# Filler matmuls on the Tensor engine around the round boundaries, and a re-spaced side-row schedule for the two max rounds

A Trainium2 kernel in raw Bass, reviewed for correctness before it was run.

## The reference

~~~python
import numpy as np
import jax
import jax.numpy as jnp
def _softmax(x, axis=-1):
    return jax.nn.softmax(x, axis=axis)
def _gelu(x):
    return jax.nn.gelu(x, approximate=True)
def _silu(x):
    return jax.nn.silu(x)
def _sigmoid(x):
    return jax.nn.sigmoid(x)
def _layernorm(x, axis=-1, eps=1e-05):
    m = jnp.mean(x, axis=axis, keepdims=True)
    v = jnp.var(x, axis=axis, keepdims=True)
    return (x - m) / jnp.sqrt(v + eps)
def _scatter_add(tgt, idx, src, axis=0):
    return tgt.at[idx].add(src)
def _segment_sum(src, seg, n):
    return jax.ops.segment_sum(src, seg, n)
kernel_name = 'mk_gnn_preln_d2_gnn_r8_b67702'
def setup_inputs(seed: int=0):
    np.random.seed(seed)
    _w = jnp.asarray
    def _rec_inputs():
        import jax
        import jax.numpy as jnp
        _gk = jax.random.key(seed)
        x = -0.0001006 + 1 * jax.random.normal(jax.random.fold_in(_gk, 1), (12500, 96), jnp.float32)
        src = jax.random.randint(jax.random.fold_in(_gk, 2), (200000,), 0, 12500, jnp.int32)
        dst = jax.random.randint(jax.random.fold_in(_gk, 3), (200000,), 0, 12500, jnp.int32)
        _o = jnp.argsort(dst, stable=True)
        src = src[_o]
        dst = dst[_o]
        edge_attr_32 = 0.000196303 + 1.00016 * jax.random.normal(jax.random.fold_in(_gk, 12), (200000, 32), jnp.float32)
        return (x, src, dst, edge_attr_32)
    x, src, dst, edge_attr_32 = _rec_inputs()
    def _L0_gnn_setup():
        import jax, jax.numpy as jnp
        import numpy as np
        N_NODES = 6250
        N_EDGES = 100000
        D_FEAT = 96
        L = 0.5
        key = jax.random.key(seed)
        k1, k2, k3 = jax.random.split(key, 3)
        h = jax.random.normal(k1, (N_NODES, D_FEAT), dtype=jnp.float32)
        src = jax.random.randint(k2, (N_EDGES,), 0, N_NODES, dtype=jnp.int64)
        dst = jax.random.randint(k3, (N_EDGES,), 0, N_NODES, dtype=jnp.int64)
        return {'h': h, 'src': src, 'dst': dst}
    _L0_gnn_all = _L0_gnn_setup()
    _L0_gnn_in = {k: v for k, v in _L0_gnn_all.items() if k in ()}
    del _L0_gnn_all
    def _L1_gnn_setup():
        import jax, jax.numpy as jnp
        import numpy as np
        N, E = (6250, 100000)
        DIN = DOUT = 96
        DE = 32
        def _egnn_conv(x, src, dst, edge_attr, W_msg, W_edge, W_root, b):
            msg = x[src] @ W_msg + edge_attr @ W_edge
            agg = jax.ops.segment_max(msg, dst, num_segments=x.shape[0])
            agg = jnp.where(jnp.isneginf(agg), 0.0, agg)
            return agg + x @ W_root + b
        key = jax.random.key(seed)
        ks = jax.random.split(key, 10)
        rn = lambda k, sh, sc: jax.random.normal(k, sh, jnp.float32) * sc
        return {'X': rn(ks[0], (N, DIN), 1.0), 'edge_index': jax.random.randint(ks[1], (2, E), 0, N, jnp.int32), 'edge_attr': rn(ks[2], (E, DE), 1.0), 'W1_msg': rn(ks[3], (DIN, DOUT), DIN ** (-0.5)), 'W1_edge': rn(ks[4], (DE, DOUT), DE ** (-0.5)), 'W1_root': rn(ks[5], (DIN, DOUT), DIN ** (-0.5)), 'b1': jnp.zeros((DOUT,), jnp.float32), 'W2_msg': rn(ks[6], (DOUT, DOUT), DOUT ** (-0.5)), 'W2_edge': rn(ks[7], (DE, DOUT), DE ** (-0.5)), 'W2_root': rn(ks[8], (DOUT, DOUT), DOUT ** (-0.5)), 'b2': jnp.zeros((DOUT,), jnp.float32)}
    _L1_gnn_all = _L1_gnn_setup()
    _L1_gnn_in = {k: v for k, v in _L1_gnn_all.items() if k in ('W1_msg', 'W1_edge', 'W1_root', 'b1', 'W2_msg', 'W2_edge', 'W2_root', 'b2')}
    del _L1_gnn_all
    return {'x': x, 'src': src, 'dst': dst, 'edge_attr_32': edge_attr_32, 'L1_gnn_W1_msg': _L1_gnn_in['W1_msg'], 'L1_gnn_W1_edge': _L1_gnn_in['W1_edge'], 'L1_gnn_W1_root': _L1_gnn_in['W1_root'], 'L1_gnn_b1': _L1_gnn_in['b1'], 'L1_gnn_W2_msg': _L1_gnn_in['W2_msg'], 'L1_gnn_W2_edge': _L1_gnn_in['W2_edge'], 'L1_gnn_W2_root': _L1_gnn_in['W2_root'], 'L1_gnn_b2': _L1_gnn_in['b2']}
def reference(x, src, dst, edge_attr_32, L1_gnn_W1_msg, L1_gnn_W1_edge, L1_gnn_W1_root, L1_gnn_b1, L1_gnn_W2_msg, L1_gnn_W2_edge, L1_gnn_W2_root, L1_gnn_b2):
    import jax
    import jax.numpy as jnp
    def _L0_gnn_ref(h, src, dst):
        import jax, jax.numpy as jnp
        import numpy as np
        N_NODES = 6250
        N_EDGES = 100000
        D_FEAT = 96
        L = 0.5
        N = h.shape[0]
        deg = jax.ops.segment_sum(jnp.ones_like(dst, dtype=h.dtype), dst, num_segments=N)
        inv_deg = (1.0 / jnp.maximum(deg, 1.0))[:, None]
        def mean_agg(x):
            msg_sum = jax.ops.segment_sum(x[src], dst, num_segments=N)
            return msg_sum * inv_deg
        neigh1 = mean_agg(h)
        neigh2 = mean_agg(neigh1)
        return L * neigh1 + (1.0 - L) * neigh2
    def _L1_gnn_ref(X, edge_index, edge_attr, W1_msg, W1_edge, W1_root, b1, W2_msg, W2_edge, W2_root, b2):
        import jax, jax.numpy as jnp
        import numpy as np
        N, E = (6250, 100000)
        DIN = DOUT = 96
        DE = 32
        def _egnn_conv(x, src, dst, edge_attr, W_msg, W_edge, W_root, b):
            msg = x[src] @ W_msg + edge_attr @ W_edge
            agg = jax.ops.segment_max(msg, dst, num_segments=x.shape[0])
            agg = jnp.where(jnp.isneginf(agg), 0.0, agg)
            return agg + x @ W_root + b
        src, dst = (edge_index[0], edge_index[1])
        c1 = jax.nn.leaky_relu(_egnn_conv(X, src, dst, edge_attr, W1_msg, W1_edge, W1_root, b1))
        c2 = jax.nn.leaky_relu(_egnn_conv(c1, src, dst, edge_attr, W2_msg, W2_edge, W2_root, b2))
        return c2
    edge_index = jnp.stack([src, dst])
    h = jnp.maximum(_layernorm(x, axis=-1), 0.0)
    x = x + _L0_gnn_ref(h, src, dst)
    h = jnp.maximum(_layernorm(x, axis=-1), 0.0)
    x = x + _L1_gnn_ref(h, edge_index, edge_attr_32, L1_gnn_W1_msg, L1_gnn_W1_edge, L1_gnn_W1_root, L1_gnn_b1, L1_gnn_W2_msg, L1_gnn_W2_edge, L1_gnn_W2_root, L1_gnn_b2)
    return x
_drawn_inputs = setup_inputs
def setup_inputs(seed=0):
    import zlib
    import numpy as np
    out = dict(_drawn_inputs(seed))
    spreads = {'L1_gnn_b1': (0.0, 0.308), 'L1_gnn_b2': (0.0, 0.31)}
    factors = {}
    for name, (base, spread) in spreads.items():
        noise = np.random.default_rng([zlib.crc32(name.encode()), seed]).standard_normal(out[name].shape)
        drawn = base * np.exp(spread * noise) if base else spread * noise
        out[name] = jnp.asarray(drawn.astype(out[name].dtype))
    for name, factor in factors.items():
        out[name] = (out[name] * factor).astype(out[name].dtype)
    return out
~~~

## The kernel before

This version passed the check below.

Parts that the change does not touch are left out, as marked.

~~~python
from contextlib import ExitStack
import numpy as np
import concourse.bass as bass
from concourse import mybir
F32 = mybir.dt.float32
BF16 = mybir.dt.bfloat16
I32 = mybir.dt.int32
U32 = mybir.dt.uint32
U8 = mybir.dt.uint8
ALU = mybir.AluOpType
ACT = mybir.ActivationFunctionType
AXIS = mybir.AxisListType
P = 128
N, D = 12500, 96
E, DE = 200000, 32
GRP = 4
GROUPS = -(-E // (P * GRP))
COLS = GROUPS * GRP
SLOTS = P * COLS
RING = 8
UNIT = 4
HOTS = 4
SCANS = 4
BLOCK = 32
PAIR = 18
PLAN = {r: {0: (50, 48, 8), 1: (44, 48, 8)} for r in (0, 1)} | {r: {0: (53, 56, 7), 1: (62, 64, 6)} for r in (2, 3)}
SWEEPS = -(-GROUPS // RING)
LAST = GROUPS - (SWEEPS - 1) * RING
W = GRP * P
WHOLE = E // P
REST = E - P * WHOLE
SIDES = {r: {e: list(range(first, first + step * n, step)) for e, (first, step, n) in PLAN[r].items()} for r in PLAN}
ASIDE = {r: {g: (e, b) for e in SIDES[r] for b, g in enumerate(SIDES[r][e])} for r in PLAN}
LISTS = {(0, 0): 32, (1, 0): 32, (0, 1): 64, (1, 1): 64, (2, 0): 96, (3, 0): 96, (2, 1): 112, (3, 1): 112}
ENDING = 32 + len(SIDES[0][0])
TILES = -(-N // P)
LEFT = N - (TILES - 1) * P
CHUNK = 7
CHUNKS = TILES // CHUNK
NPAD = P * TILES
X = D + 2
WIDE = NPAD + P
BIG = float(np.finfo(np.float32).max)
EPS = 1e-5
SLOPE = 0.01
ROUNDS = 4
ARENA = 10112
BANK = 512
PREP_START = 3
PREP_ALL = 21
PREP_MAX = 25
assert CHUNK * CHUNKS == TILES and CHUNKS % 2 == 0 and RING == 2 * UNIT and UNIT < LAST < RING
assert GRP * (GROUPS - 1) < WHOLE and REST > 0
assert all(2 <= g % RING and RING <= g < GROUPS - 1 for r in ASIDE for g in ASIDE[r])
assert all(len(ASIDE[r]) == sum(map(len, SIDES[r].values())) for r in ASIDE) and ENDING < 64 and len(SIDES[2][0]) <= 16
assert 6 * COLS <= TILES * D and N < NPAD
def known(q):
    return isinstance(q, int)
def after(q, n):
    return q >= n if known(q) else True
def pipeline(engine, body, lag):
    first = 2 + lag + (2 + lag) % 2
    pairs = (CHUNKS - first - 1) // 2
    for k in range(first):
        body(k, k % 2)
    with engine.Fori(0, pairs) as i:
        for s in range(2):
            body(i * 2 + (first + s), s)
    for k in range(first + 2 * pairs, CHUNKS + lag):
        body(k, k % 2)
def has(k, lag):
    return 0 <= k - lag < CHUNKS if known(k) else True
def gnn(nc, x, srcs, order, cur, prev, nxt, cur_r, prev_r, eat, wm1, we1, wr1, b1, wm2, we2, wr2, b2, out):
    with ExitStack() as ctx:
        def sb(name, shape, dt=F32):
            return ctx.enter_context(nc.sbuf_tensor(name, shape, dt))
        def sem(name):
            return ctx.enter_context(nc.semaphore(name))
        def sems(name, of, slots=0):
            one = (lambda n: [sem(f"{n}_slot{s}") for s in range(slots)]) if slots else sem
            return {k: one(f"{name}_{k}") for k in of}
        flags = nc.dram_tensor("flags", (SLOTS,), F32).ap()
        tables = [nc.dram_tensor(f"table{r}", (NPAD, D), F32).ap() for r in range(ROUNDS)]
# ... lines 84 to 103 left out
        def carve(at, shape, dt=F32, parts=P):
# ... lines 105 to 107 left out
            v = v if dt == F32 else v.bitcast(dt)
            names = "abcd"[:len(shape) - 1]
            if len(names) > 1:
                v = v.rearrange(f"p ({' '.join(names)}) -> p {' '.join(names)}",
                                **{c: m for c, m in zip(names, shape[1:])})
# ... lines 113 to 129 left out
        h_turned_sb = sb("h_turned_sb", [D + 1, P])
        scale = sb("scale", [P, TILES])
        rel_c = sb("rel_c", [P, 2, CHUNK])
        node_rel = sb("node_rel", [P, TILES])
        tile_at = sb("tile_at", [P, TILES])
        stats = sb("stats", [P, 2, CHUNK, 6])
        mv = sb("mv", [P, 2, CHUNK, 2])
        std = sb("std", [P, 2, CHUNK])
        rstd = sb("rstd", [P, 2, CHUNK])
        nbias = sb("nbias", [P, 2, CHUNK])
        eps = sb("eps", [P, 1])
        ident = sb("ident", [P, P])
        ident_b = sb("ident_b", [P, P], BF16)
        upto_b = sb("upto_b", [P, P], BF16)
        ones_b = sb("ones_b", [P, 1], BF16)
        iota_1 = sb("iota_1", [P, P])
        iota_b = sb("iota_b", [P, P], BF16)
        wcat = sb("wcat", [D + 1, 2, 2 * D])
        we = sb("we", [P, 2, D])
        ps = ctx.enter_context(nc.psum_tensor("ps", [P, 8 * BANK], F32))
        WIN, ROWS, RUNT, COUNT = 0, 2 * BANK, 6 * BANK, 2 * BANK
        IDS = 4 * BANK
        ids = ps[:, IDS:IDS + P]
        TRANS, PROD = 2 * BANK, 4 * BANK
        SPREAD = {0: (4 * BANK, 6 * BANK), 1: (6 * BANK, 6 * BANK), 2: (6 * BANK, 6 * BANK), 3: (4 * BANK, 6 * BANK)}
        TURN, PART = 5 * BANK, 5 * BANK + 256
        TURNED = {r: ((0, 2 * BANK) if r in (0, 3) else (0, 0)) for r in range(ROUNDS)}
        PE_LAG = {0: 2, 1: 0, 2: 0, 3: 2}
        LAG_SPREAD = {0: 1, 1: 0, 2: 0, 3: 1}
        LAG_PROD = {1: 2, 2: 2}
        LAGS = {0: 1, 1: 3, 2: 3, 3: 1}
        POOL_HOTS = {0: 3, 1: 7, 2: 5, 3: 4}
        rounds, sums, maxima, projected = range(ROUNDS), (0, 1), (2, 3), (1, 2)
        s_dst, s_next, s_src, s_w = sem("dst_in"), sem("next_dst_in"), sem("src_in"), sem("weights_in")
        s_row, flag_row, s_flags = sem("dst_rows_in"), sem("flag_row_steps"), sem("flags_stored")
        s_x = sems("x_in", range(CHUNKS // 2))
        const, xpad = sem("constants_made"), sem("x_padding_made")
        pool_go, dve_go = sem("pool_goes_on"), sem("dve_goes_on")
        prep, dveinit, cleared = sem("prep_steps"), sem("dve_init"), sem("comp_cleared")
        ranked = sem("ranks_in_psum")
        tail_in = sem("tail_rows_landed")
        side_in = {(r, e): [sem(f"side_rows_landed_{r}_{e}_batch{k}") for k in range(GRP)] for r in (0, 1, 2) for e in PLAN[r]}
        side_in |= {(3, e): side_in[2, e] for e in PLAN[3]}
        s_lists = sem("side_lists_in")
        landed = [sem(f"rows_landed_slot{k}") for k in range(RING)]
        fe_in = sems("flags_and_edge_features_in", maxima, 2)
        ids_ready, ids_placed = sem("node_ids_in_rows"), sem("column_numbers_in_psum")
        hot_ready, picked = sems("onehots_ready", rounds), sems("window_ready", rounds)
        folded = sems("window_in_comp", rounds)
        tile_ready, counted = sem("tile_onehots_ready"), sem("segments_counted")
        count_steps = sem("count_steps")
        rows_ps, scanned = sems("rows_in_psum", maxima), sems("scanned", maxima)
        runT_ps, runT_sb = sems("running_transposed", maxima), sems("running_in_sbuf", maxima)
        wins = sems("windows_copied", rounds)
        win_ps, win_sb = sems("windows_transposed", rounds), sems("windows_in_sbuf", rounds)
        spread_1h, spread_ps = sems("spread_onehots_of_pool", rounds), sems("nodes_in_psum", rounds)
        spread_1h_dve = sems("spread_onehots_of_dve", [r for r in rounds if POOL_HOTS[r] < CHUNK])
        rel_ready, stepA = sems("node_rel_ready", rounds), sems("node_steps", rounds)
        stats_done, aggr_done, std_done = (sems(n, (0, 1)) for n in ("stats_done", "aggr_done", "std_done"))
        rstd_done, nbias_done, normed = (sems(n, (0, 1)) for n in ("rstd_done", "nbias_done", "normed"))
        ht_ps, ht_sb = sems("transposed", projected), sems("transposes_copied", projected)
        prod = sems("products_ready", projected)
        h_staged, h_ps, h_sb = sem("h_tiles_staged"), sem("h_tiles_transposed"), sem("h_transposes_in_sbuf")
        act_go = sem("act_goes_on")
        root_ps, root_sb = sem("root_tiles_in_psum"), sem("root_tiles_in_sbuf")
        out_sb = sems("table_rows_ready", projected)
        tstored = sems("table_stored", rounds, 2)
        out_stored = sem("output_stored")
        STEPS = {0: 4, 1: 2, 2: 2, 3: 3}
        READ = {0: 3, 1: 1, 2: 1, 3: 1}
        def table_view(t, q):
            return t[bass.ds(q * (CHUNK * P), CHUNK * P), :].rearrange("(t p) d -> p t d", p=P)
        def chunk(buffer, q):
            return buffer[:, bass.ds(q * (CHUNK * D), CHUNK * D)].rearrange("p (t d) -> p t d", t=CHUNK)
        def came(r, slot):
            return 16 * sum(min(WHOLE - g * GRP, GRP) for k in range(r) for g in range(slot, GROUPS, RING) if g not in ASIDE[k])
        def sweeps(engine, r, body):
            marked = sorted({g // RING for g in ASIDE[r]})
            def passed(i):
                return {seat: sum(g // RING < i and g % RING == seat for g in ASIDE[r]) for seat in range(RING)}
            body(0, RING, passed(0), {})
            next_to = 1
            for at in marked + [SWEEPS - 1]:
                if next_to < at:
                    with engine.Fori(next_to, at) as i:
                        body(i, RING, passed(at), {})
                if at >= next_to:
                    body(at, RING if at < SWEEPS - 1 else LAST, passed(at), {g % RING: ASIDE[r][g] for g in ASIDE[r] if g // RING == at})
                next_to = at + 1
        def side_rows(engine, r, e, b, h):
            k, p0 = h * BLOCK // P, h * BLOCK % P
            at = LISTS[r, e] + b
            for p, byte in enumerate(numbers(engine.engine, low[at:at + 1, h * BLOCK:(h + 1) * BLOCK], (N - 1) * (4 * D)), p0):
                engine.dma_start(side[p:p + 1, e, k, 0:D].bitcast(U8), row_of(r, byte)).then_inc(side_in[r, e][k], 16)
        def tail_rows(engine, r):
            first = GRP * (GROUPS - 1)
            for p0 in range(0, REST, BLOCK):
                at = (WHOLE - first) * P + p0
                for p, byte in enumerate(numbers(engine.engine, low[ENDING:ENDING + 1, at:at + BLOCK], (N - 1) * (4 * D)), p0):
                    engine.dma_start(tail[p:p + 1, 0, 0:D].bitcast(U8), row_of(r, byte)).then_inc(tail_in, 16)
        def row_of(r, byte):
            return table_bytes[r][bass.ds(byte, 4 * D)].rearrange("(a n) -> a n", a=1)
        def side_sums(engine, r, e):
            for s in range(2):
                engine.wait_ge(tstored[r][s], 16 * (CHUNKS // 2))
            engine.wait_ge(prep, PREP_ALL)
            for b, g in enumerate(SIDES[r][e]):
                if b:
                    engine.wait_ge(picked[r], SIDES[r][e][b - 1] + 1)
                for h in range(W // BLOCK):
                    side_rows(engine, r, e, b, h)
# ... lines 241 to 248 left out
        def _(sp):
# ... lines 250 to 258 left out
            for q in range(CHUNKS):
                sp.wait_ge(normed[0], q + 1)
                sp.dma_start(table_view(tables[0], q), hbuf[:, q % 2]).then_inc(tstored[0][q % 2], 16)
                if q % 2 == 0 and 3 + q // 2 < CHUNKS // 2:
                    load_x(3 + q // 2)
                elif q == 1:
# ... lines 265 to 268 left out
            for r, e in ((0, 0), (0, 1), (2, 0), (2, 1)):
                for b, g in enumerate(SIDES[r][e]):
                    at = LISTS[r, e] + b
                    sp.dma_start(low[at:at + 1, 0:W], order[g:g + 1, :]).then_inc(s_lists, 16)
            sp.dma_start(low[ENDING:ENDING + 1, 0:W], order[GROUPS - 1:GROUPS, :]).then_inc(s_lists, 16)
            def store_table(r):
                with sp.Fori(0, CHUNKS // 2) as i:
# ... lines 276 to 281 left out
            def load_units(r):
# ... lines 283 to 294 left out
                t = 2
                for b, g in enumerate(SIDES[r][0]):
                    first = t
                    if b:
                        first = SIDES[r][0][b - 1] // UNIT + 1
                        while t < first:
                            unit(t // 2, t % 2, UNIT)
                            t += 1
                        sp.wait_ge(rows_ps[r], SIDES[r][0][b - 1] + 1)
                    for t in range(first, g // UNIT):
                        unit(t // 2, t % 2, UNIT)
                        share = g // UNIT - first
                        for h in range((t - first) * (W // BLOCK) // share, (t - first + 1) * (W // BLOCK) // share):
                            side_rows(sp, r, 0, b, h)
                    if b == 0:
# ... lines 310 to 335 left out
        def _(pool):
            pool.memset(ident[:], 0.0).then_inc(const, 1)
            pool.memset(ident_b[:], 0.0).then_inc(const, 1)
            pool.memset(upto_b[:], 1.0).then_inc(const, 1)
# ... lines 340 to 349 left out
            for to, w, step, first in ((iota_1, P, 1, 1), (iota_b, P, 1, 0), (tile_at, TILES, P, 0)):
                pool.iota(to[:], pattern=[[step, w]], base=first, channel_multiplier=0,
                          allow_small_or_imprecise_dtypes=True).then_inc(const, 1)
            pool.memset(comp[:], 0.0).then_inc(cleared, 1)
            pool.wait_ge(s_src, 16)
# ... lines 355 to 386 left out
        def _(act):
# ... lines 388 to 413 left out
            for r in range(ROUNDS):
                def copy_running(g, slot):
# ... lines 416 to 418 left out
                    act.copy(runT[:, slot % SCANS].rearrange("p k d -> p (k d)"),
                             ps[:, RUNT + slot % 2 * BANK:RUNT + slot % 2 * BANK + GRP * D]).then_inc(runT_sb[r], 1)
                def own_part(i, j):
                    past = (r - 2) * TILES + i * 2
                    if j == 4 or j == 6:
# ... lines 424 to 428 left out
                        at = bass.ds(i * (2 * D) + (j - 4) // 2 * D, D)
                        act.copy(root[:, at], ps[:, PART:PART + D]).then_inc(root_sb, 1)
                    if j == 2 or j == 4:
                        t = past + (j - 2) // 2
                        act.wait_ge(h_ps, t + 1)
                        act.copy(h_turned_sb[0:D, :], ps[0:D, TURN:TURN + P]).then_inc(h_sb, 1)
                    if j == 0 or j == 2:
                        t = past + j // 2
# ... lines 437 to 449 left out
                def fetch_pair(g, ahead):
                    b = sum(at <= g - 2 for at in SIDES[r][1])
                    if b == len(SIDES[r][1]):
                        return None
                    first = (SIDES[r][1][b - 1] + 3 if b else 2) // 2 * 2
                    if g < first:
                        return None
                    at = (g - first) // 2 * PAIR
                    if g == first and b:
                        act.wait_ge(rows_ps[r], SIDES[r][1][b - 1] + 1)
                    if at >= W:
                        return None
# ... lines 462 to 465 left out
                    for q in range(g % 2 * PAIR // 2, min(n, (g % 2 + 1) * PAIR // 2)):
                        k, p = (at + q) // P, (at + q) % P
                        act.dma_start(side[p:p + 1, 1, k, 0:D].bitcast(U8), row_of(r, ahead[q])).then_inc(side_in[r, 1][k], 16)
                    return ahead
                if r:
# ... lines 471 to 480 left out
                else:
                    for i in range(SWEEPS):
                        extract(i, RING if i < SWEEPS - 1 else LAST)
                    copy_running(GROUPS - 1, LAST - 1)
                if r == 0:
                    act.wait_ge(count_steps, 4)
# ... lines 487 to 491 left out
                def windows_of(k, s, starts):
                    w = X if r == 0 else D
                    if after(k, 2):
                        act.wait_ge(win_ps[r], k - 1)
                    for j, at in enumerate(starts):
                        act.copy(win_f[0:w, s, j, :], comp[0:w, bass.ds(at, P)]).then_inc(wins[r], 1)
                def stage_rel(k, s):
# ... lines 499 to 503 left out
                def nodes(k, s):
                    if known(k) and k == 0:
                        if r:
                            stage_rel(0, 0)
                        first = starts_of(0)
                        act.wait_ge(folded[r], COLS)
                        windows_of(0, 0, first)
                        if ahead == 2:
                            windows_of(1, 1, starts_of(1))
                    if not known(k) or k + ahead < CHUNKS:
                        coming = starts_of(k + ahead)
                    if has(k, 0):
# ... lines 516 to 518 left out
                        w = X if r == 0 else D
                        act.copy(win_c[:, s, :, 0:w], ps[:, TURNED[r][s]:TURNED[r][s] + CHUNK * P].rearrange("p (t c) -> p t c", c=P)[:, :, 0:w]
                                 ).then_inc(win_sb[r], 1)
                    if r in projected and has(k, LAG_PROD[r] + 1):
                        q, qs = k - LAG_PROD[r] - 1, (s + LAG_PROD[r] + 1) % 2
                        act.wait_ge(prod[r], q + 1)
                        if after(q, 2):
                            act.wait_ge(tstored[r + 1][qs], (q - qs) * 8)
                        pv = ps[:, PROD:PROD + CHUNK * P].rearrange("p (t c) -> p t c", c=P)
                        act.copy(nout[:, qs], pv[:, :, 0:D]).then_inc(out_sb[r], 1)
                    if r == 1 and has(k, 1):
                        deviation(1, k - 1, 1 - s)
                    if not known(k) or k + 1 < CHUNKS:
                        if r:
                            stage_rel(k + 1, 1 - s)
                    if not known(k) or k + ahead < CHUNKS:
                        windows_of(k + ahead, (s + ahead) % 2, coming)
                    if r == 1 and has(k, 1):
                        norm(1, k - 1, 1 - s)
                pipeline(act, nodes, LAGS[r])
        @block.tensor
        def _(pe):
            pe.wait_ge(const, 11)
            pe.wait_ge(prep, PREP_START)
            for a in range(0, COLS, BANK):
                b = min(a + BANK, COLS)
                pe.matmul(ps[:, a:b], upto_b[:, :], start_b[:, a:b], start=True, stop=True)
            for a in range(0, COLS, BANK):
                b = min(a + BANK, COLS)
                m = pe.matmul(ps[0:1, 4 * BANK + a:4 * BANK + b], ones_b[:, :], start_b[:, a:b], start=True, stop=True)
            m.then_inc(ranked, 1)
            for r in range(ROUNDS):
                def gathered(g, i, j, seen, here):
                    if j in here:
                        e, b = here[j]
                        for k in range(GRP):
                            pe.wait_ge(side_in[r, e][k], (b + 1 + (len(SIDES[2][e]) if r == 3 else 0)) * (P * 16))
                        return [side[:, e, k] for k in range(GRP)]
                    got = [rows[:, j, k] for k in range(GRP)]
                    held = GRP
                    if known(g) and g == GROUPS - 1:
                        pe.wait_ge(tail_in, (r + 1) * (16 * REST))
                        held = WHOLE - g * GRP
                        got[held:] = [tail[:, k] for k in range(GRP - held)]
                    pe.wait_ge(landed[j], (i - seen.get(j, 0)) * (16 * GRP) + (16 * held + came(r, j)))
                    return got
                def sum_windows(i, n, seen, here):
                    w = X if r == 0 else D
                    for j in range(n):
                        g = i * RING + j
                        pe.wait_ge(hot_ready[r], g + 1)
                        if r == 0:
                            pe.wait_ge(ids_ready, g + 1)
                        got = gathered(g, i, j, seen, here)
                        if after(g, 2):
                            pe.wait_ge(folded[r], g * GRP - GRP)
                        at = WIN + j % 2 * BANK
                        for k in range(GRP):
                            m = pe.matmul(ps[0:w, at + k * P:at + (k + 1) * P], got[k][:, 0:w], hot[:, j % HOTS, k, :],
                                          start=True, stop=True)
                        m.then_inc(picked[r], 1)
                        if r == 0:
                            pe.wait_ge(tile_ready, g + 1)
                            last = known(g) and g == GROUPS - 1
                            pe.matmul(ps[0:1, COUNT:COUNT + GRP * TILES], ones_b[:, :],
                                      tile_hot[:, j % HOTS].rearrange("p k t -> p (k t)"),
                                      start=(known(g) and g == 0), stop=last, skip_group_check=True).then_inc(counted, 1)
                def rows_of(i, g, slot, seen, here):
                    u, q = slot // UNIT, slot % UNIT
                    if q == 0:
                        pe.wait_ge(fe_in[r][u], i * 32 + 32)
                    got = gathered(g, i, slot, seen, here)
                    if after(g, 2):
                        pe.wait_ge(scanned[r], g - 1)
                    at = ROWS + slot % 2 * BANK
                    pe.matmul(ps[0:D, at:at + W], we[D:P, r - 2, :], fe[D:P, u, q * W:(q + 1) * W], start=True, stop=False)
                    for k in range(GRP):
                        m = pe.matmul(ps[0:D, at + k * P:at + (k + 1) * P], got[k][:, 0:D], ident[:, :],
                                      start=False, stop=(k == GRP - 1))
                    m.then_inc(rows_ps[r], 1)
                def back(g, slot):
                    pe.wait_ge(scanned[r], g + 1)
                    if after(g, 2):
                        pe.wait_ge(runT_sb[r], g - 1)
                    for k in range(GRP):
                        at = RUNT + slot % 2 * BANK + k * D
                        m = pe.transpose(ps[:, at:at + D], run[:, slot % SCANS, k * P:(k + 1) * P], ident[0:D, 0:D])
                    m.then_inc(runT_ps[r], 1)
                def pick(g, slot):
# ... lines 608 to 611 left out
                    for k in range(GRP):
                        at = WIN + slot % 2 * BANK + k * P
                        m = pe.matmul(ps[0:D, at:at + P], runT[:, slot % SCANS, k, :], hot[:, slot % HOTS, k, :],
                                      start=True, stop=True)
                    m.then_inc(picked[r], 1)
                def own_part(i, j):
                    past = (r - 2) * TILES + i * 2
                    if j == 3 or j == 5:
                        t = past + (j - 3) // 2
                        pe.wait_ge(h_sb, t + 1)
                        if j == 5 or not known(i) or past:
                            pe.wait_ge(root_sb, t)
                        pe.matmul(ps[:, PART:PART + D], h_turned_sb[:, :], wcat[:, r - 2, D:2 * D],
                                  start=True, stop=True).then_inc(root_ps, 1)
                    if j == 1 or j == 3:
                        t = past + (j - 1) // 2
                        pe.wait_ge(h_staged, t + 1)
                        if j == 1 and (not known(i) or past):
                            pe.wait_ge(root_sb, t)
                        pe.transpose(ps[0:D, TURN:TURN + P], h_tile[:, :], ident[:, :]).then_inc(h_ps, 1)
                def max_windows(i, n, seen, here):
                    for j in range(n):
                        g = i * RING + j
                        rows_of(i, g, j, seen, here)
                        own_part(i, j)
                        if after(g, 1):
                            back(g - 1, j - 1)
                        if after(g, 2):
                            pick(g - 2, j - 2)
                if r in sums:
                    pe.wait_ge(prep, PREP_ALL)
                    sweeps(pe, r, sum_windows)
                else:
                    if r == 2:
                        pe.wait_ge(s_w, 16 * 8)
                    sweeps(pe, r, max_windows)
                    back(GROUPS - 1, LAST - 1)
                    pick(GROUPS - 2, LAST - 2)
                    pick(GROUPS - 1, LAST - 1)
                pe.wait_ge(folded[r], COLS)
                w = X if r == 0 else D
                lag = PE_LAG[r]
                def nodes(k, s):
                    if has(k, 0):
                        pe.wait_ge(wins[r], k * CHUNK + CHUNK)
                        if lag == 0 and after(k, 1):
                            pe.wait_ge(win_sb[r], k)
                        elif lag and after(k, 2):
                            pe.wait_ge(win_sb[r], k - 1)
                        for j in range(CHUNK):
                            at = TURNED[r][s] + j * P
                            m = pe.transpose(ps[:, at:at + w], win_f[0:w, s, j, :], ident[0:w, 0:w])
                        m.then_inc(win_ps[r], 1)
                    if r in projected and has(k, LAG_PROD[r]):
                        q, qs = k - LAG_PROD[r], (s + LAG_PROD[r]) % 2
                        if r == 1:
                            pe.wait_ge(normed[1], q + 1)
                        else:
                            pe.wait_ge(stepA[2], q * STEPS[2] + STEPS[2])
                        if after(q, 1):
                            pe.wait_ge(ht_sb[r], q)
                        for j in range(CHUNK):
                            m = pe.transpose(ps[0:D, TRANS + j * P:TRANS + (j + 1) * P], root[:, (q * CHUNK + j) * D:(q * CHUNK + j + 1) * D], ident[:, :])
                        m.then_inc(ht_ps[r], 1)
                    if has(k, lag):
                        q, qs = k - lag, (s + lag) % 2
                        pe.wait_ge(win_sb[r], q + 1)
                        pe.wait_ge(spread_1h[r], q * POOL_HOTS[r] + POOL_HOTS[r])
                        if r in spread_1h_dve:
                            pe.wait_ge(spread_1h_dve[r], q * (CHUNK - POOL_HOTS[r]) + (CHUNK - POOL_HOTS[r]))
                        if lag and after(q, 2):
                            pe.wait_ge(stepA[r], (q - 2) * STEPS[r] + READ[r])
                        if lag == 0 and after(q, 1):
                            pe.wait_ge(stepA[r], (q - 1) * STEPS[r] + READ[r])
                        at_spread = SPREAD[r][qs]
                        for j in range(CHUNK):
                            m = pe.matmul(ps[:, at_spread + j * P:at_spread + j * P + w], spread_c[:, qs, j, :],
                                          win_c[:, qs, j, 0:w], start=True, stop=True)
                        m.then_inc(spread_ps[r], 1)
                    if r in projected and has(k, LAG_PROD[r]):
                        q, qs = k - LAG_PROD[r], (s + LAG_PROD[r]) % 2
                        pe.wait_ge(ht_sb[r], q + 1)
                        if after(q, 1):
                            pe.wait_ge(out_sb[r], q)
                        elif r == 1:
                            pe.wait_ge(s_w, 16 * 8)
                        for j in range(CHUNK):
                            m = pe.matmul(ps[:, PROD + j * P:PROD + j * P + D], hT[:, qs, j * P:(j + 1) * P],
                                          wcat[0:D, r - 1, 0:D], start=True, stop=True)
                        m.then_inc(prod[r], 1)
                if r in projected:
# ... lines 703 to 707 left out
        def _(dve):
            steps = [0]
            def step(ins):
                steps[0] += 1
                ins.then_inc(prep, 1)
# ... lines 713 to 715 left out
            dve.memset(xs[LEFT // 32 * 32:P, (TILES - 1) * D:], 0.0).then_inc(xpad, 1)
            step(dve.memset(eps[:], EPS))
            def stats_of(k, q, s):
                if after(q, 2):
# ... lines 720 to 744 left out
            dve.wait_ge(s_dst, 32)
            step(dve.tensor_tensor(startf, cur_i, prev_i, ALU.not_equal))
            step(dve.tensor_copy(start_b[:], startf))
            assert steps[0] == PREP_START
            step(dve.tensor_scalar(hi_i, cur_i, 7, None, ALU.arith_shift_right))
            step(dve.scalar_tensor_tensor(node1, hi_i, 1.0, startf, ALU.add, ALU.mult))
            step(dve.tensor_scalar(meta[:, 1, :], node1, 1.0, None, ALU.subtract))
            dve.wait_ge(ranked, 1)
            step(dve.tensor_copy(relf, ps[:, 0:COLS]))
            step(dve.tensor_copy(meta[:, 0, :], relf))
            incl = part[3][0:1]
            tot = ps[0:1, 4 * BANK:4 * BANK + COLS]
            dve.wait_ge(const, 11)
            step(dve.tensor_tensor_scan(incl, iota_1[0:1, 0:1].to_broadcast([1, COLS]), tot, 0.0, ALU.mult, ALU.add))
            step(dve.tensor_tensor(incl, incl, tot, ALU.subtract))
            step(dve.scalar_tensor_tensor(base[:], incl, -1.0, startf[0:1], ALU.add, ALU.add))
            step(dve.scalar_tensor_tensor(node1, cur_i, 1.0, startf, ALU.add, ALU.mult))
            step(dve.memset(rows[:, :, :, D], 1.0))
            step(dve.memset(h_turned_sb[D:D + 1], 1.0))
            step(dve.memset(side[:, :, :, D], 1.0))
            step(dve.memset(tail[:], 0.0))
            step(dve.memset(tail[:, :, D], 1.0))
            step(dve.tensor_copy(tail[:, :, D + 1], node1[:, WHOLE:COLS]))
            dve.wait_ge(s_lists, 16 * (len(ASIDE[0]) + len(ASIDE[2]) + 1))
            for at, n in ((LISTS[0, 0], len(SIDES[0][0]) + 1), (LISTS[0, 1], len(SIDES[0][1])), (LISTS[2, 0], P - LISTS[2, 0])):
                step(dve.tensor_scalar(low[at:at + n, 0:W], low[at:at + n, 0:W], float(4 * D), None, ALU.mult))
            assert steps[0] == PREP_ALL
            for r in range(ROUNDS):
# ... lines 773 to 784 left out
                def fold(g, slot):
                    w = X if r == 0 else D
                    dve.wait_ge(picked[r], g + 1)
                    for j, at in enumerate(numbers(dve.engine, base[0:1, bass.ds(g * GRP, GRP)])):
                        if not (known(g) and g * GRP + j == 0):
                            dve.wait_ge(folded[r], g * GRP + j)
                        win = comp[0:w, bass.ds(at, P)]
                        of = WIN + slot % 2 * BANK + j * P
                        dve.tensor_tensor(win, win, ps[0:w, of:of + P], ALU.add).then_inc(folded[r], 1)
                def scan(i, g, slot):
                    if slot % UNIT == 0:
# ... lines 796 to 808 left out
                def windows(g, slot):
                    dve.wait_ge(picked[r], g + 1)
                    for j, at in enumerate(numbers(dve.engine, base[0:1, bass.ds(g * GRP, GRP)])):
                        if not (known(g) and g == 0 and j == 0):
                            dve.wait_ge(folded[r], g * GRP + j)
                        of = WIN + slot % 2 * BANK + j * P
                        dve.tensor_copy(comp[0:D, bass.ds(at, P)], ps[0:D, of:of + P]).then_inc(folded[r], 1)
                def stage_ids(g, j, here):
                    if after(g, RING):
# ... lines 818 to 865 left out
                if r == 0:
                    dve.wait_ge(counted, GROUPS)
                    count = ps[0:1, COUNT:COUNT + GRP * TILES].rearrange("p (k t) -> p t k", k=GRP)
                    dve.tensor_reduce(counts[:], count, AXIS.X, ALU.add).then_inc(count_steps, 1)
# ... lines 870 to 885 left out
                def nodes(k, s):
# ... lines 887 to 896 left out
                    if r in projected and has(k, LAG_PROD[r]):
                        q, qs = k - LAG_PROD[r], (s + LAG_PROD[r]) % 2
                        dve.wait_ge(ht_ps[r], q + 1)
                        if after(q, 2):
                            dve.wait_ge(prod[r], q - 1)
                        dve.tensor_copy(hT[0:D, qs, :], ps[0:D, TRANS:TRANS + CHUNK * P]).then_inc(ht_sb[r], 1)
                    if r == 1 and has(k, 1):
                        invert(1, k - 1, 1 - s)
# ... lines 905 to 949 left out
_INS = ["x", "srcs", "order", "cur", "prev", "nxt", "cur_r", "prev_r", "eat", "W1_msg", "W1_edge", "W1_root", "b1",
        "W2_msg", "W2_edge", "W2_root", "b2"]
def kernel(x, src, dst, edge_attr_32, L1_gnn_W1_msg, L1_gnn_W1_edge, L1_gnn_W1_root, L1_gnn_b1,
# ... lines 953 to 968 left out
    for name, value in zip(_INS, values):
        a = np.ascontiguousarray(value)
        arrays[f"in_{name}"] = a
        args.append(nc.dram_tensor(f"in_{name}", a.shape, mybir.dt.from_np(a.dtype), kind="ExternalInput").ap())
    args.append(nc.dram_tensor("out_0", (N, D), F32, kind="ExternalOutput").ap())
# ... lines 974 to 977 left out
~~~

## The change

The Tensor engine idles at the end of each edge sweep and in the first chunks of each node phase, so its clock gate falls back to the slow rate. The change fills those gaps with short fp32 identity matmuls into 128 PSUM columns that no other code uses (`SPARE = 8 * BANK - P`), with counts per gap in `IDLE`, apart from a literal 7 in the last groups of the sum sweeps. It also replaces the arithmetic `PLAN` by explicit group lists in `SIDES`. In rounds 2 and 3 the groups fetched row by row from the SP queue are thereby spaced about evenly and end at 383 instead of 389.

~~~diff
--- before.py
+++ after.py
@@ -22,16 +22,16 @@
 HOTS = 4
 SCANS = 4
 BLOCK = 32
 PAIR = 18
-PLAN = {r: {0: (50, 48, 8), 1: (44, 48, 8)} for r in (0, 1)} | {r: {0: (53, 56, 7), 1: (62, 64, 6)} for r in (2, 3)}
+SIDES = {r: {0: list(range(50, 390, 48)), 1: list(range(44, 390, 48))} for r in (0, 1)}
+SIDES |= {r: {0: [55, 110, 164, 219, 274, 330, 383], 1: list(range(62, 390, 64))} for r in (2, 3)}
 SWEEPS = -(-GROUPS // RING)
 LAST = GROUPS - (SWEEPS - 1) * RING
 W = GRP * P
 WHOLE = E // P
 REST = E - P * WHOLE
-SIDES = {r: {e: list(range(first, first + step * n, step)) for e, (first, step, n) in PLAN[r].items()} for r in PLAN}
-ASIDE = {r: {g: (e, b) for e in SIDES[r] for b, g in enumerate(SIDES[r][e])} for r in PLAN}
+ASIDE = {r: {g: (e, b) for e in SIDES[r] for b, g in enumerate(SIDES[r][e])} for r in SIDES}
 LISTS = {(0, 0): 32, (1, 0): 32, (0, 1): 64, (1, 1): 64, (2, 0): 96, (3, 0): 96, (2, 1): 112, (3, 1): 112}
 ENDING = 32 + len(SIDES[0][0])
 TILES = -(-N // P)
 LEFT = N - (TILES - 1) * P
@@ -147,8 +147,9 @@
         wcat = sb("wcat", [D + 1, 2, 2 * D])
         we = sb("we", [P, 2, D])
         ps = ctx.enter_context(nc.psum_tensor("ps", [P, 8 * BANK], F32))
         WIN, ROWS, RUNT, COUNT = 0, 2 * BANK, 6 * BANK, 2 * BANK
+        SPARE = 8 * BANK - P
         IDS = 4 * BANK
         ids = ps[:, IDS:IDS + P]
         TRANS, PROD = 2 * BANK, 4 * BANK
         SPREAD = {0: (4 * BANK, 6 * BANK), 1: (6 * BANK, 6 * BANK), 2: (6 * BANK, 6 * BANK), 3: (4 * BANK, 6 * BANK)}
@@ -167,10 +168,10 @@
         pool_go, dve_go = sem("pool_goes_on"), sem("dve_goes_on")
         prep, dveinit, cleared = sem("prep_steps"), sem("dve_init"), sem("comp_cleared")
         ranked = sem("ranks_in_psum")
         tail_in = sem("tail_rows_landed")
-        side_in = {(r, e): [sem(f"side_rows_landed_{r}_{e}_batch{k}") for k in range(GRP)] for r in (0, 1, 2) for e in PLAN[r]}
-        side_in |= {(3, e): side_in[2, e] for e in PLAN[3]}
+        side_in = {(r, e): [sem(f"side_rows_landed_{r}_{e}_batch{k}") for k in range(GRP)] for r in (0, 1, 2) for e in SIDES[r]}
+        side_in |= {(3, e): side_in[2, e] for e in SIDES[3]}
         s_lists = sem("side_lists_in")
         landed = [sem(f"rows_landed_slot{k}") for k in range(RING)]
         fe_in = sems("flags_and_edge_features_in", maxima, 2)
         ids_ready, ids_placed = sem("node_ids_in_rows"), sem("column_numbers_in_psum")
@@ -194,8 +195,9 @@
         root_ps, root_sb = sem("root_tiles_in_psum"), sem("root_tiles_in_sbuf")
         out_sb = sems("table_rows_ready", projected)
         tstored = sems("table_stored", rounds, 2)
         out_stored = sem("output_stored")
+        IDLE = [(8, 0, 0), (6, 4, 0), (1, 3, 0), (4, 1, 4), (1, 1, 1)]
         STEPS = {0: 4, 1: 2, 2: 2, 3: 3}
         READ = {0: 3, 1: 1, 2: 1, 3: 1}
         def table_view(t, q):
             return t[bass.ds(q * (CHUNK * P), CHUNK * P), :].rearrange("(t p) d -> p t d", p=P)
@@ -546,8 +548,11 @@
             for a in range(0, COLS, BANK):
                 b = min(a + BANK, COLS)
                 m = pe.matmul(ps[0:1, 4 * BANK + a:4 * BANK + b], ones_b[:, :], start_b[:, a:b], start=True, stop=True)
             m.then_inc(ranked, 1)
+            def spin(n):
+                for _ in range(n):
+                    pe.matmul(ps[:, SPARE:SPARE + P], ident[:, :], ident[:, :], start=True, stop=True)
             for r in range(ROUNDS):
                 def gathered(g, i, j, seen, here):
                     if j in here:
                         e, b = here[j]
@@ -582,8 +587,10 @@
                             last = known(g) and g == GROUPS - 1
                             pe.matmul(ps[0:1, COUNT:COUNT + GRP * TILES], ones_b[:, :],
                                       tile_hot[:, j % HOTS].rearrange("p k t -> p (k t)"),
                                       start=(known(g) and g == 0), stop=last, skip_group_check=True).then_inc(counted, 1)
+                        if known(g) and g >= GROUPS - 7:
+                            spin(7 if g < GROUPS - 1 else 0)
                 def rows_of(i, g, slot, seen, here):
                     u, q = slot // UNIT, slot % UNIT
                     if q == 0:
                         pe.wait_ge(fe_in[r][u], i * 32 + 32)
@@ -647,12 +654,15 @@
                     sweeps(pe, r, max_windows)
                     back(GROUPS - 1, LAST - 1)
                     pick(GROUPS - 2, LAST - 2)
                     pick(GROUPS - 1, LAST - 1)
+                spin(IDLE[0][0])
                 pe.wait_ge(folded[r], COLS)
                 w = X if r == 0 else D
                 lag = PE_LAG[r]
                 def nodes(k, s):
+                    first, second, third = IDLE[k + 1] if known(k) and k + 1 < len(IDLE) else (0, 0, 0)
+                    spin(first)
                     if has(k, 0):
                         pe.wait_ge(wins[r], k * CHUNK + CHUNK)
                         if lag == 0 and after(k, 1):
                             pe.wait_ge(win_sb[r], k)
@@ -663,8 +673,9 @@
                             m = pe.transpose(ps[:, at:at + w], win_f[0:w, s, j, :], ident[0:w, 0:w])
                         m.then_inc(win_ps[r], 1)
                     if r in projected and has(k, LAG_PROD[r]):
                         q, qs = k - LAG_PROD[r], (s + LAG_PROD[r]) % 2
+                        spin(third)
                         if r == 1:
                             pe.wait_ge(normed[1], q + 1)
                         else:
                             pe.wait_ge(stepA[2], q * STEPS[2] + STEPS[2])
@@ -674,8 +685,9 @@
                             m = pe.transpose(ps[0:D, TRANS + j * P:TRANS + (j + 1) * P], root[:, (q * CHUNK + j) * D:(q * CHUNK + j + 1) * D], ident[:, :])
                         m.then_inc(ht_ps[r], 1)
                     if has(k, lag):
                         q, qs = k - lag, (s + lag) % 2
+                        spin(second)
                         pe.wait_ge(win_sb[r], q + 1)
                         pe.wait_ge(spread_1h[r], q * POOL_HOTS[r] + POOL_HOTS[r])
                         if r in spread_1h_dve:
                             pe.wait_ge(spread_1h_dve[r], q * (CHUNK - POOL_HOTS[r]) + (CHUNK - POOL_HOTS[r]))
~~~

## The check

The check is the build for the chip, then a run in the instruction-level simulator with its race detector on. The run must end, and the outputs must be finite and agree with the reference within bounds. The ways it can end:

A. it passes
B. a data race: two accesses to the same memory (SBUF, PSUM or DRAM) that nothing orders, a PSUM bank conflict among them
C. a semaphore race: a wait that different increments can meet, or an increment or clear that is not ordered with a wait and can change what the wait sees
D. deadlock or hang: instructions wait on each other for ever, whether the build finds the cycle, the simulator stops, or the run times out
E. NaN or inf turns up in an output or on the way
F. wrong values: finite, but they differ from the reference by more than the check allows
G. a read of memory that was never written or still holds another tile's data, or an access out of bounds
H. the build refuses the kernel: no space, an operand or instruction that the hardware rules do not allow, or a check of the builder such as low-precision accumulation
I. the chip stops the program with an error

## The review, before the run

**Side-row schedule.** GROUPS is 391, RING 8, SWEEPS 49 and LAST 7.
- Rounds 0 and 1 expand to the same lists as before: 50..386 and 44..380, eight each.
- Rounds 2 and 3, side 0, is now 55, 110, 164, 219, 274, 330, 383. The seats modulo 8 are 7, 6, 4, 3, 2, 2, 7, so the `2 <= g % RING` assertion holds. There is no collision with 62..382.
- Groups 382 and 383 share sweep 47. `marked` is a set, and `here` becomes `{6: (1, 5), 7: (0, 6)}`, so both are handled.
- `passed` and `came` count per seat from `ASIDE`, so the `landed[j]` waits follow the moved seats.
- The list lengths stay 7 and 6, so `LISTS`, `s_lists` and the round 3 offset `len(SIDES[2][e])` are unchanged.

**SP unit order.** The ranges run 2–12, 14–26, 28–40, 42–53, 55–67, 69–81 and 83–94, and the skipped units come from the `while t < first` loop. Each range hands out all 16 blocks. The wait `rows_ps >= SIDES[r][0][b - 1] + 1` comes after the unit holding that group is issued, even for 55 and 219, which are last in their unit, so there is no cycle. Units 95–97 now depend on the omitted tail of `load_units`; formerly only unit 97 followed. A hard-coded tail would hang, but the loop's style suggests a general one.

**Filler operands and flags.** `ident` is complete at `const >= 11`, and fp32 matmuls with it already exist. `start=True` clears written-bits in bank 7 only. Every other use of that bank is a single start/stop matmul or a transpose, and the open `COUNT` group is in bank 2. No semaphore count changes.

**Bytes.** `SPARE` is 3968..4095. Odd-slot `RUNT` ends at 3584+384 = 3968. The 6*BANK spread ends at 3840+98 = 3938, and `tot` ends at 3612. No bytes overlap.

**Banks.** `SPARE` is in bank 7, and so are the spread tiles j = 4..6 at 3584 and up.
- Sweep ends of rounds 0 and 1: bank 7 has no other user.
- `spin(8)` after the max sweeps: the final `pick` consumes `runT` of group 390, so the running copies should be finished. Its waits are in omitted lines.
- Nodes of rounds 0 and 3: PE lag is 2 and the buffers alternate. Bank 7 is first filled for q = 1 in `nodes(3)`, after that call's spins, and no spins follow. Safe.
- Nodes of rounds 1 and 2: PE lag is 0 and both `SPREAD` entries are 6*BANK. `nodes(0)` ends with the spread matmuls and `m.then_inc(spread_ps[r], 1)`, which lets the reader start on banks 6 and 7. `nodes(1)` then opens with `spin(first)`, one write to bank 7 with no wait before it.

The wait protecting that bank, `pe.wait_ge(stepA[r], (q - 1) * STEPS[r] + READ[r])`, stands after `spin(second)`. The three later fillers of `nodes(1)` are therefore not ordered after the read either. `nodes(2)` issues four more straight after spread 1, then four and one. `nodes(3)` issues one of each. Four fp32 matmuls beside a read of about 7×96 columns very likely overlap in time as well.

The Trainium skill, "PSUM — Partial Sum Buffer", says a TensorE write and a VectorE or ScalarE access to one bank and quadrant collide even at disjoint columns, and that guarding must be by bank and quadrant. Both accesses here cover all 128 partitions.

The older code respects this. In `own_part`, the `root_sb` wait at `j == 1` before writing `TURN` counts reads of `PART`, which shares no bytes with `TURN`, only bank 5. `WIN`, `ROWS` and `RUNT` alternate by whole banks.

**Least trusted place.** `spin(first)` and `spin(second)` in `nodes` for k = 1..3 of rounds 1 and 2, against the reader of `SPREAD`. If the detector compared PSUM by bytes only, this would pass.

Numerics are unchanged, since the filler columns are never read.

A 0.30, B 0.58, C 0.01, D 0.04, E 0.005, F 0.02, G 0.01, H 0.025, I 0.01

Forecast: B

## The result

The version failed with a data race.

~~~text
PsumBankConflict: PSUM bank conflict (core 0): DVE READ(ps) and the earlier PE WRITE(ps) both use PSUM bank 7, partitions 0-31, and nothing orders them: the earlier instruction is PE instruction #3872 and engine DVE is only synchronized with PE instructions through #3861. Two engines may not access one 2048-byte PSUM bank within the same 32-partition quadrant at the same time, reads included and whether or not their bytes overlap (here partitions 0-127 on PE and 0-127 on DVE): the bank is one single-ported RAM per partition and the hardware does not arbitrate. On trn2 the NEFF runs to completion and NRT reports TRAINIUM_NC_ERROR_TYPE_PSUM_COLLISION (NRT_EXEC_COMPLETED_WITH_ERR, code 1004), a colliding read can return corrupted data and a colliding Activation or DVE write is mostly dropped; measured for every pairing of a PE write, an Activation read or write and a DVE read or write in one block, clean across quadrants and across banks. Order the two with a semaphore wait, or put them on different banks. (neuron-cc's scheduler fences such pairs, in a pass concourse does not run; Tile serializes the accesses to each PSUM bank.)
Prior Instruction I-123245 :  PE Matmult out=[dt.float32@ps_set+3968:[[4096, 128], [1, 128]]] in=[dt.float32@ident_set:[[128, 128], [1, 128]], dt.float32@ident_set:[[128, 128], [1, 128]]] start_tensor_calc=True stop_tensor_calc=True tile_size=(128, 128) tile_position=(0, 0) 
Current Instruction I-154047 : DVE TensorTensor wait:S[nodes_in_psum_1]>=1 out=[dt.float32@arena_set+7644:[[10112, 128], [1, 672]]] in=[dt.float32@ps_set+3072:[[4096, 128], [128, 7], [1, 96]], dt.float32@scale_set:[[98, 128], [1, 7], [0, 96]]] op=AluOpType.mult  update:S[node_steps_1]++1
~~~

## The repair

A later version passed the same check. Against the failing version:

~~~diff
--- before.py
+++ after.py
@@ -142,19 +142,19 @@
         ident_b = sb("ident_b", [P, P], BF16)
         upto_b = sb("upto_b", [P, P], BF16)
         ones_b = sb("ones_b", [P, 1], BF16)
         iota_1 = sb("iota_1", [P, P])
         iota_b = sb("iota_b", [P, P], BF16)
         wcat = sb("wcat", [D + 1, 2, 2 * D])
         we = sb("we", [P, 2, D])
         ps = ctx.enter_context(nc.psum_tensor("ps", [P, 8 * BANK], F32))
         WIN, ROWS, RUNT, COUNT = 0, 2 * BANK, 6 * BANK, 2 * BANK
-        SPARE = 8 * BANK - P
+        SPARE = 3 * BANK
         IDS = 4 * BANK
         ids = ps[:, IDS:IDS + P]
         TRANS, PROD = 2 * BANK, 4 * BANK
         SPREAD = {0: (4 * BANK, 6 * BANK), 1: (6 * BANK, 6 * BANK), 2: (6 * BANK, 6 * BANK), 3: (4 * BANK, 6 * BANK)}
         TURN, PART = 5 * BANK, 5 * BANK + 256
         TURNED = {r: ((0, 2 * BANK) if r in (0, 3) else (0, 0)) for r in range(ROUNDS)}
         PE_LAG = {0: 2, 1: 0, 2: 0, 3: 2}
         LAG_SPREAD = {0: 1, 1: 0, 2: 0, 3: 1}
         LAG_PROD = {1: 2, 2: 2}
@@ -190,19 +190,19 @@
         rstd_done, nbias_done, normed = (sems(n, (0, 1)) for n in ("rstd_done", "nbias_done", "normed"))
         ht_ps, ht_sb = sems("transposed", projected), sems("transposes_copied", projected)
         prod = sems("products_ready", projected)
         h_staged, h_ps, h_sb = sem("h_tiles_staged"), sem("h_tiles_transposed"), sem("h_transposes_in_sbuf")
         act_go = sem("act_goes_on")
         root_ps, root_sb = sem("root_tiles_in_psum"), sem("root_tiles_in_sbuf")
         out_sb = sems("table_rows_ready", projected)
         tstored = sems("table_stored", rounds, 2)
         out_stored = sem("output_stored")
-        IDLE = [(8, 0, 0), (6, 4, 0), (1, 3, 0), (4, 1, 4), (1, 1, 1)]
+        IDLE = {r: [(6, 4, 0), (1, 3, 0), (4, 0, 4), (0, 0, 2)] if r in projected else [(6, 0, 0), (1, 0, 0)] for r in rounds}
         STEPS = {0: 4, 1: 2, 2: 2, 3: 3}
         READ = {0: 3, 1: 1, 2: 1, 3: 1}
         def table_view(t, q):
             return t[bass.ds(q * (CHUNK * P), CHUNK * P), :].rearrange("(t p) d -> p t d", p=P)
         def chunk(buffer, q):
             return buffer[:, bass.ds(q * (CHUNK * D), CHUNK * D)].rearrange("p (t d) -> p t d", t=CHUNK)
         def came(r, slot):
             return 16 * sum(min(WHOLE - g * GRP, GRP) for k in range(r) for g in range(slot, GROUPS, RING) if g not in ASIDE[k])
         def sweeps(engine, r, body):
@@ -649,44 +649,44 @@
                     pe.wait_ge(prep, PREP_ALL)
                     sweeps(pe, r, sum_windows)
                 else:
                     if r == 2:
                         pe.wait_ge(s_w, 16 * 8)
                     sweeps(pe, r, max_windows)
                     back(GROUPS - 1, LAST - 1)
                     pick(GROUPS - 2, LAST - 2)
                     pick(GROUPS - 1, LAST - 1)
-                spin(IDLE[0][0])
+                spin(8)
                 pe.wait_ge(folded[r], COLS)
                 w = X if r == 0 else D
                 lag = PE_LAG[r]
                 def nodes(k, s):
-                    first, second, third = IDLE[k + 1] if known(k) and k + 1 < len(IDLE) else (0, 0, 0)
+                    first, second, third = IDLE[r][k] if known(k) and k < len(IDLE[r]) else (0, 0, 0)
                     spin(first)
                     if has(k, 0):
                         pe.wait_ge(wins[r], k * CHUNK + CHUNK)
                         if lag == 0 and after(k, 1):
                             pe.wait_ge(win_sb[r], k)
                         elif lag and after(k, 2):
                             pe.wait_ge(win_sb[r], k - 1)
                         for j in range(CHUNK):
                             at = TURNED[r][s] + j * P
                             m = pe.transpose(ps[:, at:at + w], win_f[0:w, s, j, :], ident[0:w, 0:w])
                         m.then_inc(win_ps[r], 1)
                     if r in projected and has(k, LAG_PROD[r]):
                         q, qs = k - LAG_PROD[r], (s + LAG_PROD[r]) % 2
+                        if after(q, 1):
+                            pe.wait_ge(ht_sb[r], q)
                         spin(third)
                         if r == 1:
                             pe.wait_ge(normed[1], q + 1)
                         else:
                             pe.wait_ge(stepA[2], q * STEPS[2] + STEPS[2])
-                        if after(q, 1):
-                            pe.wait_ge(ht_sb[r], q)
                         for j in range(CHUNK):
                             m = pe.transpose(ps[0:D, TRANS + j * P:TRANS + (j + 1) * P], root[:, (q * CHUNK + j) * D:(q * CHUNK + j + 1) * D], ident[:, :])
                         m.then_inc(ht_ps[r], 1)
                     if has(k, lag):
                         q, qs = k - lag, (s + lag) % 2
                         spin(second)
                         pe.wait_ge(win_sb[r], q + 1)
                         pe.wait_ge(spread_1h[r], q * POOL_HOTS[r] + POOL_HOTS[r])
                         if r in spread_1h_dve:
~~~

## Which parts matter

Each of these was run through the same check:

- the repair without its part at lines 677 to 677 (from `spin(third)`) of the failing version: passed the check
- the repair without its part at lines 682 to 683 (from `if after(q, 1):`) of the failing version: passed the check
- only the part of the repair at lines 151 to 151 (from `SPARE = 8 * BANK - P`) of the failing version: failed with a data race ("PsumBankConflict: PSUM bank conflict (core 0): Activation READ(ps) and the earlier PE WRITE(ps) both use PSUM bank 3, partitions 0-31, and nothing orders them: the earlier instruction is PE instruction #2038 and engine Activation is only synchronized with PE instructions through #2034. Two engines may not access one 2048-byte PSUM bank within the same 32-partition quadrant at the same time, reads included and whether or not their bytes overlap (here partitions 0-127 on PE and 0-127 on Activation): the bank is one single-ported RAM per partition and the h")
- the repair without its part at lines 663 to 663 (from `first, second, third = IDLE[k + 1] if known(k) and k + 1 < len(IDLE) e`) of the failing version: was refused by the build ("ValueError: too many values to unpack (expected 3) /   line 541, in gnn: @block.tensor /   line 718, in _: pipeline(pe, nodes, max(LAGS[r], PE_LAG[r]))")
- only the part of the repair at lines 658 to 658 (from `spin(IDLE[0][0])`) of the failing version: failed with a data race, as before
- only the part of the repair at lines 677 to 677 (from `spin(third)`) of the failing version: failed with a data race, as before

## Why

**The fault.** The fillers write `SPARE = 8 * BANK - P`, columns 3968..4095, in PSUM bank 7 (3584..4095). In rounds 1 and 2 both `SPREAD` entries are `6 * BANK`. Tiles 4 to 6 of each spread product start at 3584, 3712 and 3840, so they lie in bank 7 too. No bytes are shared, but the bank is.

In `nodes(1)`, `spin(first)` and `spin(second)` both stand before `pe.wait_ge(stepA[r], (q - 1) * STEPS[r] + READ[r])`. That wait is the one that holds PE back until the previous chunk has been read. For q = 1 in round 1 it asks for 1, which is the increment `S[node_steps_1]++` made by the very DVE instruction in the message.

**The numbers**, counting PE matmuls and transposes from 1, waits not counted:
- Ranks 8, round 0 sweep 391·5 = 1955, sweep-end fillers 6·7 = 42, `spin(IDLE[0][0])` 8: 2013.
- Round 0 nodes: 98 transposes, 98 spread matmuls, 14 fillers: 2223.
- Round 1 sweep 391·4 = 1564, then 42 and 8: 3837.
- `nodes(0)`: 6 fillers, 7 transposes, 4 fillers, 7 spread matmuls: 3861.
- `nodes(1)`: 1 filler (3862), 7 transposes (3869), 3 fillers (3870..3872).

So #3861 is the last spread matmul of chunk 0, which releases the DVE through `S[nodes_in_psum_1]>=1`. #3872 is the third filler of `spin(second)`. The DVE multiply reads from 3072 in steps of 128, bank 7 included. Nothing orders it against #3862 or #3870..#3872.

**The repair.** Two things remove the fault together.
- `SPARE = 3 * BANK` takes the fillers out of the spread banks. It cannot do the job alone. Bank 3 also holds the upper part of `TRANS` and of `TURNED` at `2 * BANK`, and the odd-slot `ROWS`.
- The run with only that line failed at #2038 against an Activation read. By the same count #2034 is the last transpose of round 0's `nodes(1)`, and #2035..#2038 are the four fillers that opened `nodes(2)`. They are unordered with the copy of chunk 1 out of `TURNED`.
- The new `IDLE` drops those fillers in rounds 0 and 3. In rounds 1 and 2 it has no `second` from `nodes(2)` on, where `TRANS` has just been written and its reader is not yet awaited.

Keeping bank 7 with only the new `IDLE` was not run. It still has `(1, 3, 0)` for `nodes(1)`, so the same conflict would be expected.

This is a cure. In the printed lines, the remaining bank 3 fillers stand either before PE's own writes there in that phase or after a wait on the reader. For example, `back(GROUPS - 1, LAST - 1)` waits for `scanned` to reach 391 before `spin(8)`.

**Parts without effect on the race.**
- `spin(8)` has the value of `IDLE[0][0]`; alone it left the race as before.
- The changed lookup at line 663 belongs to the new `IDLE`, which it reads by round; without it the build stops at the unpacking, so that run says nothing of the race.
- Moving the `ht_sb` wait ahead of `spin(third)` is not needed. Each half was left out on its own and the check passed; leaving out both was not run. The end of the previous `nodes` call already waits with `pe.wait_ge(ht_sb[r], q + 1)`.
- The `SIDES` change stays in the repaired version, which passes.

**Not settled.** The simulator stopped in round 1, so the failing version's round 2, with the same layout and order, was not reached. Which of the dropped fillers other than #2035..#2038 had to go was not run one by one.

## On a chip

Yes, if the accesses overlap in time. The Trainium skill, "PSUM — Partial Sum Buffer", reports that a TensorE write together with a VectorE read of one bank and quadrant raised the collision error (status 1004) even at disjoint columns, and that colliding reads mostly return wrong data. How often the fillers would meet the read here was not measured.

## The review in hindsight

The review chose B and named the right place. The deciding step was to list what shares bank 7 with `SPARE` after finding no byte overlap, and then to see that the `stepA` wait "stands after `spin(second)`". It also named the three later fillers of `nodes(1)`. By count the tool's #3872 is the last of these; the opening `spin(first)` that the review put first, #3862, is unordered with the read as well.

It kept 0.30 on a pass, for a detector that compares PSUM by bytes only. The check's ending B names a PSUM bank conflict, which speaks against that. So does the review's own evidence: it had found a wait in `own_part` that counts reads of `PART` before `TURN` is written, though the two share only bank 5. That shows the existing code already being ordered by bank.

Its clearance of round 0 with bank 7 fits the run, which went through round 0 without a report. Its doubt about the omitted tail of `load_units` is closed by the repaired version, which keeps the new `SIDES` and passes. The matmul count that identifies #3861 and #3872 could have been made from the shown lines beforehand, but it was not needed for the verdict.

## What to carry to other kernels

Work whose result nobody reads is still an access to its PSUM bank. When scratch columns are picked in PSUM, list every other user of that 2 KiB bank in every phase, not only of those bytes, and find the wait that orders each access by another engine, read or write, before or after the scratch write. Instructions inserted ahead of an existing wait lose the protection that wait gave to what followed it. Moving the scratch to another bank starts the same search afresh: here, with the move alone, the run stopped earlier, in round 0, at an Activation conflict on the new bank.
